# A change to a kernel

A Trainium2 kernel in raw Bass. Each change is traced through the code before it is run; then its result is given, and at the end why.

## The kernel

This version passes the check below. Parts that the changes do not touch are left out, as marked.

~~~python
import concourse.bass as bass
from concourse import mybir
from contextlib import ExitStack
def gnn_moe_layer_kernel(
    nc: bass.Bass,
    x: bass.AP,
    src: bass.AP,
    dst: bass.AP,
    edge_weight: bass.AP,
    gnn_W: bass.AP,
    gnn_bias: bass.AP,
    gamma: bass.AP,
# ... lines 13 to 18 left out
    b2: bass.AP,
    h_table: bass.AP,
    edge_list: bass.AP,
    out: bass.AP,
):
    fp32 = mybir.dt.float32
    fp16 = mybir.dt.float16
    bf16 = mybir.dt.bfloat16
    i32 = mybir.dt.int32
# ... lines 28 to 30 left out
    AX = mybir.AxisListType
    ds = bass.ds
    P = 128
    N, D = x.shape
    E = src.shape[0]
    NE, _, HID = W1.shape
    KD = D // P
    KH = HID // P
    NT = -(-N // P)
    PAD = NT * P - N
    EPS = 1e-5
    WSCALE = 64.0
    GC = 4
    NG = 4
    TC = GC * NG
    COLS = E // P
    LEFT = E - COLS * P
# ... lines 48 to 54 stand in the diff
    QC = 4
    QROWS = QC * P
    MAXQ = E // QROWS + 1 + NT
    SLOTS = 32
# ... lines 59 to 61 left out
    assert BLK == SLOTS and -(-MAXQ // RQ) + 1 <= edge_list.shape[0] // (BLK * P)
    assert QROWS == 512 and RQ == 8 and GQ == 2
    SB = 4
    NSB = (NT - 2) // SB
    assert NT == 2 + SB * NSB and NSB % 2 == 0
    NHC = NE * KH
    YPS = SB * NE + SB
    assert YPS % 3 == 0
    ctx = ExitStack()
    with ctx:
        ctx.enter_context(nc.allow_non_contiguous_dma(reason="small constants, one element per row"))
        def sb(name, shape, dt):
            return ctx.enter_context(nc.sbuf_tensor(name, shape, dt))
        def sem(name):
            return ctx.enter_context(nc.semaphore(name))
        chosen = sb("chosen", [P, GC, NB], fp32)
        w_high = sb("w_high", [P, CH], fp16)
        pos_f = sb("pos_f", [P, TC], fp32)
        pos_i = sb("pos_i", [P, TC], i32)
# ... lines 81 to 88 stand in the diff
        nch_f = sb("nch_f", [P, NB], fp32)
        ones_f = sb("ones_f", [P, P], fp32)
        start_f = sb("start_f", [P, NB + 1], fp32)
        start_i = sb("start_i", [P, NB + 1], i32)
        some_i = sb("some_i", [P, NB + 1], i32)
        gstart_i = sb("gstart_i", [P, NB + 1], i32)
        gahead_i = sb("gahead_i", [P, NB], i32)
        run_row = sb("run_row", [1, 1, NB], fp32)
        blocks_f = sb("blocks_f", [P, 1], fp32)
        blocks_i = sb("blocks_i", [P, 1], i32)
        blocks_n = sb("blocks_n", [P, 1], i32)
        ident = sb("ident", [P, P], fp32)
        iota_i = sb("iota_i", [P, P], i32)
        iota_h = sb("iota_h", [P, P], fp16)
        iota_b = sb("iota_b", [P, NB], bf16)
        ones_b = sb("ones_b", [P, P], bf16)
        before_b = sb("before_b", [P, P], bf16)
        zero_h = sb("zero_h", [1, 512], fp16)
        one_h = sb("one_h", [1, P], fp16)
        bias_f = sb("bias_f", [1, D], fp32)
        bias_hl = sb("bias_hl", [1, 2 * D], fp16)
# ... lines 110 to 114 left out
        b2_t = sb("b2_t", [P, SB, D], fp32)
        w_t = sb("w_t", [P, KD, D], fp32)
        w1h = sb("w1h", [P, NE, KD, HID], fp16)
# ... lines 118 to 132 left out
        row_id = [sb(f"row_id{j}", [P, SEG], i32) for j in range(BLK // SEG)]
        stage = sb("stage", [P, SLOTS * 2 * D], fp16)
        room = sb("room", [P, 4 * CH], fp32)
        acc = sb("acc", [P, 2, SB, D], fp32)
        xT = [sb(f"xT{i}", [P, KD, P], fp32) for i in range(2)]
        xTh = sb("xTh", [P, 2, KD, SB * P], fp16)
        xTl = sb("xTl", [P, 2, KD, SB * P], fp16)
        h32 = sb("h32", [P, 4, 512], fp32)
        hh = sb("hh", [P, 2, KH, 512], fp16)
        hl = sb("hl", [P, 2, KH, 512], fp16)
# ... lines 143 to 155 left out
        target = room[:, 0:SLOTS * P].bitcast(fp16)
        dst_i = room[:, 0:CH].bitcast(i32)
        wgt = room[:, CH:2 * CH]
        bucket = room[:, 2 * CH:3 * CH]
        row_in_tile = room[:, 3 * CH:4 * CH]
        src_i = h32[:, :, :].rearrange("p a b -> p (a b)")[:, 0:CH].bitcast(i32)
# ... lines 162 to 167 stand in the diff
        psA, psH, psY, psT, psM = bank[0], bank[2:4], [bank[4], bank[5], bank[1]], bank[6], bank[7]
        ps_count, ps_run = bank[2], bank[0:2]
        s_pad = sem("s_pad")
        s_edges = sem("s_edges")
        s_small = sem("s_small")
        s_b2z = sem("s_b2z")
        s_const = sem("s_const")
        s_constv = sem("s_constv")
# ... lines 176 to 186 stand in the diff
        s_ranks = sem("s_ranks")
        s_read = sem("s_read")
# ... lines 189 to 195 stand in the diff
        s_ln = sem("s_ln")
        s_own = sem("s_own")
        s_lntr = sem("s_lntr")
        s_lnt = sem("s_lnt")
# ... lines 200 to 233 left out
        def reached(eng, s, value, gate=True):
            if isinstance(value, int):
                if value > 0:
                    eng.wait_ge(s, value)
                return
            eng.wait_ge(s, value)
            if gate:
                eng.sem_inc(s_gate, 1)
        clear_v = edge_list.rearrange("(p a) c -> p (a c)", p=P)
        NCLR = clear_v.shape[1] // zeros_rec.shape[1]
        assert NCLR * zeros_rec.shape[1] == clear_v.shape[1]
# ... lines 245 to 248 left out
        @block.sync
        def _(sp):
            sp.wait_ge(s_pad, 3)
            for t, a in ((src_i, src), (dst_i, dst), (wgt, edge_weight)):
# ... lines 253 to 258 stand in the diff
                sp.dma_start(bet[:, k:k + 1], beta[k * P:(k + 1) * P].rearrange("(p c) -> p c", c=1)).then_inc(s_small, 16)
                sp.dma_start(wr_t[:, k, :], Wr[k * P:(k + 1) * P, :]).then_inc(s_small, 16)
                sp.dma_start(w_t[:, k, :], gnn_W[k * P:(k + 1) * P, :]).then_inc(s_small, 16)
            for e in range(NE):
                for m in range(KH):
                    sp.dma_start(b1_t[:, e * KH + m:e * KH + m + 1],
                                 b1[e, m * P:(m + 1) * P].rearrange("(p c) -> p c", c=1)).then_inc(s_small, 16)
            for q in range(SB):
                sp.dma_start(b2_t[32 * q:32 * q + NE, q, :], b2[:, :]).then_inc(s_small, 16)
            sp.dma_start(br_t[:, :], br.rearrange("(a n) -> a n", a=1)).then_inc(s_small, 16)
            sp.dma_start(bias_f[:, :], gnn_bias.rearrange("(a n) -> a n", a=1)).then_inc(s_small, 16)
            for n in range(2 * NE):
                e, second = n // 2, n % 2
                if n >= NWS:
                    sp.wait_ge(s_wlo, n - NWS + 1)
                w = (W2[e].rearrange("(k p) n -> p k n", p=P) if second
# ... lines 275 to 284 stand in the diff
            reached(sp, s_hhl, 1)
            sp.dma_start(h_table[0:P - PAD, :], hrow_hl[PAD:P, :]).then_inc(s_hst, 16)
            with sp.Fori(2, NT) as b:
                reached(sp, s_ln, b)
                sp.dma_start(xt[0][:, :], x[ds(b * P - PAD, P), :]).then_inc(s_xload, 16)
                reached(sp, s_hhl, b)
                sp.dma_start(h_table[ds((b - 1) * P - PAD, P), :], hrow_hl[:, :]).then_inc(s_hst, 16)
            reached(sp, s_hhl, NT)
# ... lines 293 to 300 stand in the diff
                             list_v[ds(b, 1), :, :].rearrange("b p n -> p (b n)")).then_inc(s_recl, 16)
            def relay(b):
                reached(sp, s_tgt, (b - 2) * RG)
                load_block(b + 1)
                reached(sp, s_recl, 16 * (b + 2))
                for k in range(SLOTS):
                    reached(sp, s_gat[k], 16 * (b + 1), gate=False)
                    if k % QC == QC - 1:
                        sp.sem_inc(s_gath, 1)
            load_block(0)
            sp.wait_ge(s_recl, 16)
            for b in range(3):
                relay(b)
            with sp.Fori(3, blocks) as b:
                relay(b)
        @block.gpsimd
        def _(pool):
            nc.gpsimd.memset(ident[:, :], 0.0).then_inc(s_const, 1)
            nc.gpsimd.memset(before_b[:, :], 1.0).then_inc(s_const, 1)
            nc.gpsimd.iota(iota_i[:, :], pattern=[[1, P]], base=0, channel_multiplier=0).then_inc(s_const, 1)
            pool.wait_ge(s_const, 3)
            nc.gpsimd.affine_select(out=ident[:, :], in_=ident[:, :], compare_op=ALU.not_equal, fill=1.0,
                                    base=0, pattern=[[-1, P]], channel_multiplier=1).then_inc(s_const, 1)
            nc.gpsimd.affine_select(out=before_b[:, :], in_=before_b[:, :], compare_op=ALU.is_gt, fill=0.0,
                                    base=0, pattern=[[1, P]], channel_multiplier=-1).then_inc(s_const, 1)
            for n in range(2 * NE):
                e, second = n // 2, n % 2
                hi = (w2h if second else w1h)[:, e, :, :].rearrange("p k n -> p (k n)")
# ... lines 329 to 349 stand in the diff
                reached(pool, s_gath, (b - 1) * RQ + (j + 1) * SEG // QC)
                first = ((b % RECB) * BLK + j * SEG) * 4
                nc.gpsimd.tensor_copy(row_id[j][:, :], rec[:, ds(first, SEG * 4)].rearrange(
                    "p (r c) -> p r c", c=4)[:, :, 0]).then_inc(s_ids, 1)
            def gather(b):
                reached(pool, s_recl, 16 * (b + 1))
                ids(b, 0)
                for j in range(BLK // SEG):
# ... lines 358 to 360 left out
                    for k in range(j * SEG, (j + 1) * SEG):
                        if k % QC == 0:
                            reached(pool, s_summed, b * RQ + k // QC + 1)
                        pool.indirect_dma_start(
                            out=stage[:, k * 2 * D:(k + 1) * 2 * D], out_offset=None, in_=h_table[:, :],
                            in_offset=bass.IndirectOffsetOnAxis(ap=row_id[j][:, k % SEG:k % SEG + 1], axis=0),
                        ).then_inc(s_gat[k], 16)
            gather(0)
            with pool.Fori(1, blocks) as b:
                gather(b)
        @block.scalar
        def _(act):
            for n in range(2 * NE):
# ... lines 374 to 391 stand in the diff
                        nc.scalar.activation(lnt[:, :, :].rearrange("p k n -> p (k n)"), psT[:, 0:KD * P],
                                             ACT.Copy).then_inc(s_lnt, 1)
                    if tile and g == 3:
                        reached(act, s_hmm, i + 1)
                        reached(act, s_hst, 16 * i)
# ... lines 397 to 407 stand in the diff
                act.dma_start(xt[par][:, :], x[ds(b * P - PAD, P), :]).then_inc(s_xl[par], 16)
            def transposed(b, par, spar, q):
                reached(act, s_tr, b + 1)
                reached(act, s_lgm, b - 1)
                reached(act, s_xTl, b - 1)
                for k in range(KD):
                    nc.scalar.activation(xT[par][:, k, :], psT[:, k * P:(k + 1) * P], ACT.Identity,
                                         scale=gam[:, k:k + 1], bias=bet[:, k:k + 1])
                for k in range(KD):
                    last = nc.scalar.activation(xTh[:, spar, k, q * P:(q + 1) * P], psT[:, k * P:(k + 1) * P],
                                                ACT.Identity, scale=gam[:, k:k + 1], bias=bet[:, k:k + 1])
                last.then_inc(s_xTh, 1)
            def gelus(f, e):
# ... lines 421 to 423 left out
                for m in range(KH):
                    reached(act, s_w1, n0 + m + 1)
                    reached(act, s_hl, n0 + m - 3)
                    nc.scalar.activation(h32[:, m, :], psH[m % 2][:, :], ACT.Gelu,
                                         scale=1.0 / WSCALE, bias=b1_t[:, e * KH + m:e * KH + m + 1])
                    nc.scalar.activation(hh[:, e % 2, m, :], psH[m % 2][:, :], ACT.Gelu,
                                         scale=1.0 / WSCALE,
# ... lines 431 to 434 left out
            def weights_T(f):
                reached(act, s_wtr, f + 1)
                nc.scalar.activation(wT[:, :], psM[:, P:2 * P], ACT.Copy).then_inc(s_wT, 1)
# ... lines 438 to 451 left out
            def store(f, fpar):
                reached(act, s_yadd, (f + 1) * YPS)
                if isinstance(f, int) and f == 0:
                    act.dma_start(out[0:P - PAD, :], acc[PAD:P, 0, 0, :]).then_inc(s_ost, 16)
                    act.dma_start(out[P - PAD:2 * P - PAD, :], acc[:, 0, 1, :]).then_inc(s_ost, 16)
# ... lines 457 to 460 left out
            act.wait_ge(s_hrow, NT)
            act.dma_start(xt[0][PAD:P, :], x[0:P - PAD, :]).then_inc(s_xl[0], 16)
            act.dma_start(xt[1][:, :], x[P - PAD:2 * P - PAD, :]).then_inc(s_xl[1], 16)
# ... lines 464 to 467 left out
            def pair(j, last):
                for h in range(2):
                    s, f = 2 * j + 1 + h, 2 * j + h
                    for q in range(SB):
                        b = 2 + (2 * j + h) * SB + q
                        more = not (last and h == 1 and q == SB - 1)
# ... lines 474 to 476 left out
            with act.Fori(1, NSB // 2 - 1) as j:
# ... lines 478 to 484 left out
        def _(dve):
            nc.vector.memset(src_i[:, COLS:CH], N).then_inc(s_pad, 1)
            nc.vector.memset(dst_i[:, COLS:CH], 0).then_inc(s_pad, 1)
            nc.vector.memset(wgt[:, COLS:CH], 0.0).then_inc(s_pad, 1)
# ... lines 489 to 497 stand in the diff
            nc.vector.memset(one_h[:, :], 1.0)
            nc.vector.memset(start_f[:, 0:1], 0.0)
            nc.vector.memset(acc[:, 0, :, :].rearrange("p q d -> p (q d)"), 0.0)
# ... lines 501 to 503 left out
            nc.vector.memset(ix[:, :, :].rearrange("p q n -> p (q n)"), 0)
            nc.vector.memset(wfull[:, :, :].rearrange("p q n -> p (q n)"), 0.0)
            dve.wait_ge(s_const, 3)
# ... lines 507 to 512 stand in the diff
            def then(ins):
                own[0] += 1
                ins.then_inc(s_prep, 1)
                dve.wait_ge(s_prep, own[0])
            dve.wait_ge(s_edges, 16 * 6)
            then(nc.vector.tensor_scalar(src_i[:, :], src_i[:, :], PAD, None, ALU.add))
            row_bits, bucket_bits = row_in_tile[:, :].bitcast(i32), bucket[:, :].bitcast(i32)
            then(nc.vector.tensor_scalar(row_bits, src_i[:, :], P - 1, None, ALU.bitwise_and))
# ... lines 521 to 547 stand in the diff
            then(nc.vector.tensor_tensor_scan(start_f[:, 1:NB + 1], ones_f[:, 0:NB], nch_f[:, :], 0.0,
                                              ALU.mult, ALU.add))
            then(nc.vector.tensor_copy(start_i[:, :], start_f[:, :]))
            then(nc.vector.tensor_scalar(run_row[0:1, 0, :], start_f[0:1, 0:NB], float(QROWS), None, ALU.mult))
            then(nc.vector.tensor_scalar(blocks_i[:, :], start_f[:, NT:NT + 1], float(RQ - 1), None, ALU.add))
            then(nc.vector.tensor_scalar(blocks_n[:, :], blocks_i[:, :], 3, None, ALU.logical_shift_right))
            then(nc.vector.tensor_scalar(some_i[:, :], start_f[:, :], float(GQ - 1), None, ALU.add))
            then(nc.vector.tensor_scalar(gstart_i[:, :], some_i[:, :], 1, None, ALU.logical_shift_right))
            then(nc.vector.tensor_scalar(some_i[:, :], start_f[:, :], float(RQ), None, ALU.add))
            then(nc.vector.tensor_scalar(some_i[:, :], some_i[:, :], 1, None, ALU.logical_shift_right))
            then(nc.vector.tensor_tensor(gahead_i[:, :], some_i[:, 0:NB], gstart_i[:, 1:NB + 1], ALU.min))
            dve.sem_inc(s_tables, 1)
            def normalise(out_ap, in_ap, s, base, twice=False):
# ... lines 561 to 563 left out
                reached(dve, s, base + 2, gate=False)
                if twice:
                    nc.vector.tensor_scalar(ve[:, :], mv[:, 1:2], 1.0 + EPS, EPS * EPS, ALU.mult, ALU.add).then_inc(s, 1)
                else:
                    nc.vector.tensor_scalar(ve[:, :], mv[:, 1:2], EPS, None, ALU.add).then_inc(s, 1)
                reached(dve, s, base + 3, gate=False)
                nc.vector.tensor_scalar(rs[:, :].bitcast(i32), ve[:, :].bitcast(i32), -0.5, float(0x5F3759DF),
                                        ALU.mult, ALU.add).then_inc(s, 1)
                nc.vector.tensor_scalar(vh[:, :], ve[:, :], -0.5, None, ALU.mult).then_inc(s, 1)
                for k in range(3):
                    reached(dve, s, base + 5 + 2 * k, gate=False)
                    nc.vector.scalar_tensor_tensor(rq[:, :], rs[:, :], rs[:, 0:1], vh[:, :], ALU.mult,
                                                   ALU.mult).then_inc(s, 1)
                    reached(dve, s, base + 6 + 2 * k, gate=False)
                    nc.vector.scalar_tensor_tensor(rs[:, :], rq[:, :], 1.5, rs[:, :], ALU.add,
# ... lines 579 to 584 stand in the diff
                nc.vector.tensor_copy(run_row[0:1, 0, :],
                                      ps_run[g % 2][0:1, GC * NB:(GC + 1) * NB]).then_inc(s_run, 1)
                for c in range(GC):
                    last = nc.vector.scalar_tensor_tensor(
                        chosen[:, c, :], ps_run[g % 2][:, c * NB:(c + 1) * NB], 1.0, onehot[:, g, c, :], ALU.mult, ALU.mult,
                        accum_out=pos_f[:, g * GC + c:g * GC + c + 1])
                last.then_inc(s_read, 1)
            def split_row(n):
# ... lines 593 to 605 stand in the diff
                        reached(dve, s_lntr, i)
                        normalise(zb[0][:, :], xt[0][:, :], s_own, OWN * i).then_inc(s_ln, 1)
                reached(dve, s_read, (i + 1) * NG, gate=False)
                nc.vector.tensor_copy(pos_i[:, :], pos_f[:, :]).then_inc(s_pos, 1)
                reached(dve, s_pos, 5 * i + 1, gate=False)
                nc.vector.tensor_scalar(pos_a[:, :], pos_i[:, :], -BLK * P, None, ALU.bitwise_and).then_inc(s_pos, 1)
                nc.vector.tensor_scalar(pos_b[:, :], pos_i[:, :], P - 1, 5, ALU.bitwise_and,
                                        ALU.logical_shift_left).then_inc(s_pos, 1)
                nc.vector.tensor_scalar(pos_c[:, :], pos_i[:, :], 7, BLK - 1, ALU.logical_shift_right,
                                        ALU.bitwise_and).then_inc(s_pos, 1)
                reached(dve, s_pos, 5 * i + 4, gate=False)
# ... lines 617 to 631 stand in the diff
                at = (g % RG) * (GQ * QC * 2 * P)
                field = (g % (RECB * RG)) * (GQ * QC * 4)
                for c in range(GQ * QC):
                    for part in range(2):
                        last = nc.vector.tensor_scalar(
                            target[:, ds(at + (2 * c + part) * P, P)], iota_h[:, :],
                            rec[:, ds(field + 4 * c + 1, 1)], rec[:, ds(field + 4 * c + 2 + part, 1)],
                            ALU.is_equal, ALU.mult)
                last.then_inc(s_tgt, 1)
            def table(t, b, biggest):
                return dve.value_load(t[0:1, ds(b, 1)], min_val=0, max_val=biggest)
            def ahead(b, k):
                first, end = table(gstart_i, b, MAXQ), table(gahead_i, b, MAXQ)
                with dve.If(first + k < end):
                    if k < 2:
                        target_rows(first + k)
                    else:
                        with dve.Fori(first + k, end) as g:
                            target_rows(g)
            def rest(b):
                first, end = table(gahead_i, b, MAXQ), table(gstart_i, b + 1, MAXQ)
                with dve.If(first < end):
                    with dve.Fori(first, end) as g:
                        target_rows(g)
            def epilogue(b, par, spar, q, loads, s):
                rows = acc[:, spar, q, :]
                reached(dve, s_agg, b + 1, gate=False)
                reached(dve, s_xl[par], 16 * loads, gate=False)
                if not isinstance(s, int) or s > 1:
                    reached(dve, s_ost, 16 * s, gate=False)
                nc.vector.tensor_tensor(rows, xt[par][:, :], psA[:, 0:D], ALU.add).then_inc(s_own3, 1)
                reached(dve, s_own3, OWN3 * b + 1, gate=False)
                nc.vector.tensor_tensor(rows, rows, psA[:, D:2 * D], ALU.add).then_inc(s_x1, 1)
                reached(dve, s_x1, b + 1, gate=False)
                reached(dve, s_tr, b - 1, gate=False)
                normalise(zb[par][:, :], rows, s_own3, OWN3 * b + 1, twice=True).then_inc(s_z, 1)
            def x_low(b, par, spar, q):
                reached(dve, s_xTh, b + 1, gate=False)
                nc.vector.tensor_tensor(xTl[:, spar, :, q * P:(q + 1) * P], xT[par][:, :, :],
                                        xTh[:, spar, :, q * P:(q + 1) * P], ALU.subtract).then_inc(s_xTl, 1)
# ... lines 672 to 678 left out
            def finalise(s):
                base = 8 * s
                reached(dve, s_top, 2 * (SB * s + 2), gate=False)
                nc.vector.tensor_tensor(diff[:, :], mx[:, :, 1], mx[:, :, 0], ALU.subtract).then_inc(s_diff, 1)
                nc.vector.tensor_copy(ixf[:, :, :], ix[:, :, 0:2]).then_inc(s_fin, 1)
                reached(dve, s_exp, s + 1, gate=False)
                nc.vector.tensor_scalar(den[:, :], ex[:, :], 1.0, WSCALE, ALU.add, ALU.mult).then_inc(s_fin, 1)
# ... lines 686 to 688 left out
                nc.vector.tensor_tensor(tw[:, :, 1], ex[:, :], tw[:, :, 0], ALU.mult).then_inc(s_fin, 1)
                for k, eq in enumerate((eq0, eq1)):
                    nc.vector.tensor_tensor(eq[:, :, :], iota8[:, :, :], ixf[:, :, k:k + 1].to_broadcast([P, SB, NE]),
                                            ALU.is_equal).then_inc(s_fin, 1)
                reached(dve, s_fin, base + 6, gate=False)
                for k, eq in enumerate((eq0, eq1)):
                    nc.vector.tensor_tensor(eq[:, :, :], eq[:, :, :], tw[:, :, k:k + 1].to_broadcast([P, SB, NE]),
                                            ALU.mult).then_inc(s_fin, 1)
                reached(dve, s_fin, base + 8, gate=False)
                reached(dve, s_wtr, s, gate=False)
                nc.vector.tensor_tensor(wfull[:, :, 0:NE], eq0[:, :, :], eq1[:, :, :], ALU.add).then_inc(s_wf, 1)
            def h_low(f, e):
                for m in range(KH):
                    reached(dve, s_hh, f * NHC + e * KH + m + 1, gate=False)
                    nc.vector.tensor_tensor(hl[:, e % 2, m, :], h32[:, m, :], hh[:, e % 2, m, :],
                                            ALU.subtract).then_inc(s_hl, 1)
            def add_b2(f, fpar):
                reached(dve, s_wf, f + 1, gate=False)
                for q in range(SB):
                    reached(dve, s_y, f * YPS + q + 1, gate=False)
                    nc.vector.tensor_tensor(acc[:, fpar, q, :], acc[:, fpar, q, :], psY[q % 3][:, 0:D],
                                            ALU.add).then_inc(s_yadd, 1)
            def add_expert(f, fpar, e):
                for q in range(SB):
# ... lines 713 to 715 left out
                    nc.vector.scalar_tensor_tensor(acc[:, fpar, q, :], psY[(SB + e * SB + q) % 3][:, 0:D], wfull[:, q, e:e + 1],
                                                   acc[:, fpar, q, :], ALU.mult, ALU.add).then_inc(s_yadd, 1)
            def step(s, q, f, spar, b, loads, more=True):
# ... lines 719 to 739 left out
                if b is not None:
                    top2(b, q)
                if f is not None and q == SB - 1:
                    add_expert(f, 1 - spar, 2 * q + 1)
# ... lines 744 to 749 stand in the diff
            for q in range(2):
                step(0, q, None, 0, q, 1)
            def pair(j, last):
                for h in range(2):
                    for q in range(SB):
                        b = 2 + (2 * j + h) * SB + q
                        step(2 * j + 1 + h, q, 2 * j + h, 1 - h, b, 2 + 4 * j + 2 * h + q // 2,
                             not (last and h == 1 and q == SB - 1))
            pair(0, False)
            with dve.Fori(1, NSB // 2 - 1) as j:
                pair(j, False)
            pair(NSB // 2 - 1, True)
            for q in range(SB):
                step(None, q, NSB, 1, None, None, False)
        @block.tensor
        def _(pe):
# ... lines 766 to 788 stand in the diff
                    copies = ps[:, 0:(GC + 1) * NB].rearrange("p (c b) -> p c b", b=NB)
                    nc.tensor.matmul(copies, ones_f[0:1, 0:P], run_row[0:1, :, :].to_broadcast([1, GC + 1, NB]),
                                     start=True, stop=False)
                    for c in range(GC):
                        n = GC - c
                        nc.tensor.matmul(copies[:, c + 1:, :], ones_b[:, :],
                                         onehot[:, g, c:c + 1, :].to_broadcast([P, n, NB]), start=False, stop=False)
                    nc.tensor.matmul(ps[:, 0:NG_B], before_b[:, :], flat[g], start=False,
                                     stop=True).then_inc(s_ranks, 1)
                    if tile and g == 1:
                        reached(pe, s_ln, i + 1)
                        reached(pe, s_lnt, i)
                        for k in range(KD):
                            last = nc.tensor.transpose(psT[:, k * P:(k + 1) * P], zb[0][:, k * P:(k + 1) * P], ident[:, :])
                        last.then_inc(s_lntr, 1)
                    if tile and g == 2:
                        reached(pe, s_lnt, i + 1)
                        reached(pe, s_hrow, i)
                        for k in range(KD):
                            last = nc.tensor.matmul(psM[:, 0:D], lnt[:, k, :], w_t[:, k, :], start=(k == 0),
                                                    stop=(k == KD - 1))
                        last.then_inc(s_hmm, 1)
            pe.wait_ge(s_small, 16 * NSMALL)
            turn(0, True)
            with pe.Fori(1, NT) as i:
                turn(i, True)
            with pe.Fori(NT, TURNS) as i:
                turn(i, False)
            pe.wait_ge(s_bias, 3)
            pe.wait_ge(s_wlo, 2 * NE)
            pe.wait_ge(s_hrow, NT)
            pe.wait_ge(s_read, TURNS * NG)
            pe.sem_inc(s_summed, RQ)
            def chunks(b):
                reached(pe, s_x1, b)
                nc.tensor.matmul(psA[:, :], one_h[:, :], bias_hl[:, :], start=True, stop=False)
                lo_t = pe.value_load(start_i[0:1, ds(b, 1)], min_val=0, max_val=MAXQ)
                hi_t = pe.value_load(start_i[0:1, ds(b + 1, 1)], min_val=1, max_val=MAXQ)
                with pe.Fori(lo_t, hi_t) as t:
                    reached(pe, s_tgt, t // GQ + 1)
                    at, rows = (t % RQ) * (QC * 2 * P), (t % RQ) * (QC * 2 * D)
                    for c in range(QC):
                        nc.tensor.matmul(psA[:, :], target[:, ds(at + 2 * c * P, P)],
                                         stage[:, ds(rows + 2 * c * D, 2 * D)], start=False, stop=False)
                        last = nc.tensor.matmul(psA[:, 0:D], target[:, ds(at + (2 * c + 1) * P, P)],
                                                stage[:, ds(rows + 2 * c * D, D)], start=False, stop=False)
                    last.then_inc(s_summed, 1)
                nc.tensor.matmul(psA[:, :], zero_h[:, 0:P], zero_h[:, :], start=False,
                                 stop=True).then_inc(s_agg, 1)
            def transposes(b, par):
                reached(pe, s_z, b + 1)
                reached(pe, s_xTh, b)
                for k in range(KD):
                    last = nc.tensor.transpose(psT[:, k * P:(k + 1) * P], zb[par][:, k * P:(k + 1) * P], ident[:, :])
                last.then_inc(s_tr, 1)
            def logits(b, par):
# ... lines 845 to 847 left out
                for k in range(KD):
                    last = nc.tensor.matmul(psM[:, 0:NE], xT[par][:, k, :], wr_t[:, k, :], start=False,
                                            stop=(k == KD - 1))
                last.then_inc(s_lgm, 1)
            def hidden(f, fpar, e):
                for m in range(KH):
                    reached(pe, s_hh, f * NHC + e * KH + m - 1)
                    col = slice(m * P, (m + 1) * P)
                    for k in range(KD):
                        wh, wl = w1h[:, e, k, col], w1l[:, e, k, col]
                        xh, xl = xTh[:, fpar, k, :], xTl[:, fpar, k, :]
                        for n, (a, c) in enumerate(((wh, xh), (wh, xl), (wl, xh))):
                            last = nc.tensor.matmul(psH[m % 2][:, :], a, c, start=(k == 0 and n == 0),
                                                    stop=(k == KD - 1 and n == 2))
                    last.then_inc(s_w1, 1)
            def expert(f, e):
                reached(pe, s_hl, f * NHC + (e + 1) * KH)
                for q in range(SB):
                    reached(pe, s_yadd, f * YPS + SB + e * SB + q - 2)
                    rows = slice(q * P, (q + 1) * P)
                    for m in range(KH):
                        ah, al = hh[:, e % 2, m, rows], hl[:, e % 2, m, rows]
                        for n, (a, c) in enumerate(((ah, w2h), (ah, w2l), (al, w2h))):
                            last = nc.tensor.matmul(psY[(SB + e * SB + q) % 3][:, 0:D], a, c[:, e, m, :], start=(m == 0 and n == 0),
                                                    stop=(m == KH - 1 and n == 2))
                    last.then_inc(s_y, 1)
# ... lines 874 to 916 left out
def kernel(**inputs):
# ... lines 918 to 930 left out
    edge_list = nc.dram_tensor("edge_list", (66 * 4096, 4), f32).ap()
# ... lines 932 to 935 left out
~~~

## The check

Each version is built for the chip and then run in the instruction-level simulator with its race detector on. The run must end, and the outputs must be finite and agree with the reference within bounds. A version can fail by a data race, a semaphore race, a deadlock, NaN or inf, wrong values, a read of memory that it has not written, or a refusal by the build. The simulator fills memory that was never written with NaN and refuses most reads of bytes that still belong to an earlier tile.

## Change 1, to the kernel above

~~~diff
--- before.py
+++ after.py
@@ -48,7 +48,7 @@
     TURNS = -(-(COLS + (LEFT > 0)) // TC)
     CH = TURNS * TC
     NB = NT + 2
-    assert NB * GC <= 512 and NT < TURNS and PAD > 0
+    assert NB * GC <= 512 and NT < TURNS - 2 and NT % 2 == TURNS % 2 == 0 and PAD > 0
     BLK = 32
     SEG = 8
     RECB = 4
@@ -81,8 +81,11 @@
         pos_a = sb("pos_a", [P, TC], i32)
         pos_b = sb("pos_b", [P, TC], i32)
         pos_c = sb("pos_c", [P, TC], i32)
-        list_row = [sb(f"list_row{g}", [P, GC], i32) for g in range(NG)]
-        record = [sb(f"record{g}", [P, GC, 4], fp32) for g in range(NG)]
+        list_row = [[sb(f"list_row{t}_{g}", [P, GC], i32) for g in range(NG)] for t in range(2)]
+        record = [[sb(f"record{t}_{g}", [P, GC, 4], fp32) for g in range(NG)] for t in range(2)]
+        bucket_h = sb("bucket_h", [P, CH], fp16)
+        bucket_no = sb("bucket_no", [P, NB], fp32)
+        cnt_part = sb("cnt_part", [P, NB], fp32)
         cnt_f = sb("cnt_f", [P, NB], fp32)
         cnt_i = sb("cnt_i", [P, NB], i32)
         nch_i = sb("nch_i", [P, NB], i32)
@@ -162,6 +165,8 @@
         zeros_rec = hh[:, :, :, :].rearrange("p a b c -> p (a b c)").bitcast(fp32)[:, 0:1056]
         onehot = hl[:, :, :, :].rearrange("p a b c -> p (a b c)").bitcast(bf16)[:, 0:TC * NB].rearrange(
             "p (g c b) -> p g c b", g=NG, c=GC)
+        compared = hl[:, :, :, :].rearrange("p a b c -> p (a b c)")[:, 0:2 * CH].rearrange(
+            "p (n c) -> p n c", n=2)
         wstage = stage[:, :].bitcast(fp32).rearrange("p (a b) -> p a b", b=KD * HID)
         NWS = wstage.shape[1]
         bank = [ctx.enter_context(nc.psum_tensor(f"bank{i}", [P, 512], fp32)) for i in range(8)]
@@ -176,11 +181,10 @@
         s_wload = [sem(f"s_wload{i}") for i in range(NWS)]
         s_whi = sem("s_whi")
         s_wlo = sem("s_wlo")
-        s_wtmp = sem("s_wtmp")
         s_bias = sem("s_bias")
         s_prep = sem("s_prep")
         s_oh = sem("s_oh")
-        s_ohused = sem("s_ohused")
+        s_cntp = sem("s_cntp")
         s_counted = sem("s_counted")
         s_tables = sem("s_tables")
         s_run = sem("s_run")
@@ -189,7 +193,7 @@
         s_pos = sem("s_pos")
         s_row = sem("s_row")
         s_rec = sem("s_rec")
-        s_scat = [sem(f"s_scat{g}") for g in range(NG)]
+        s_scat = [[sem(f"s_scat{t}_{g}") for g in range(NG)] for t in range(2)]
         s_clear = sem("s_clear")
         s_zt = sem("s_zt")
         s_xload = sem("s_xload")
@@ -253,6 +257,10 @@
                 sp.dma_start(t[:, 0:COLS], a[0:COLS * P].rearrange("(p c) -> p c", p=P)).then_inc(s_edges, 16)
                 sp.dma_start(t[0:LEFT, COLS:COLS + 1],
                              a[COLS * P:E].rearrange("(p c) -> p c", c=1)).then_inc(s_edges, 16)
+            sp.wait_ge(s_zt, 1)
+            for i in range(NCLR):
+                w_ = zeros_rec.shape[1]
+                sp.dma_start(clear_v[:, i * w_:(i + 1) * w_], zeros_rec[:, :]).then_inc(s_clear, 16)
             sp.wait_ge(s_b2z, 1)
             for k in range(KD):
                 sp.dma_start(gam[:, k:k + 1], gamma[k * P:(k + 1) * P].rearrange("(p c) -> p c", c=1)).then_inc(s_small, 16)
@@ -275,10 +283,6 @@
                      else W1[e].rearrange("(k p) n -> p k n", p=P))
                 dst_w = wstage[:, n % NWS, :].rearrange("p (k n) -> p k n", k=KH if second else KD)
                 sp.dma_start(dst_w, w).then_inc(s_wload[n % NWS], 16)
-            sp.wait_ge(s_zt, 1)
-            for i in range(NCLR):
-                w_ = zeros_rec.shape[1]
-                sp.dma_start(clear_v[:, i * w_:(i + 1) * w_], zeros_rec[:, :]).then_inc(s_clear, 16)
             sp.dma_start(xt[0][PAD:P, :], x[0:P - PAD, :]).then_inc(s_xload, 16)
             reached(sp, s_ln, 1)
             sp.dma_start(xt[0][:, :], x[P - PAD:2 * P - PAD, :]).then_inc(s_xload, 16)
@@ -293,8 +297,9 @@
             sp.dma_start(h_table[(NT - 1) * P - PAD:N, :], hrow_hl[:, :]).then_inc(s_hst, 16)
             sp.wait_ge(s_tables, 1)
             blocks = sp.value_load(blocks_n[0:1, 0:1], min_val=-(-NT // RQ), max_val=-(-MAXQ // RQ))
-            for g in range(NG):
-                sp.wait_ge(s_scat[g], 16 * GC * TURNS)
+            for t in range(2):
+                for g in range(NG):
+                    sp.wait_ge(s_scat[t][g], 16 * GC * (TURNS // 2))
             list_v = edge_list.rearrange("(b p r) c -> b p (r c)", p=P, r=BLK)
             def load_block(b):
                 sp.dma_start(rec[:, ds((b % RECB) * BLK * 4, BLK * 4)],
@@ -329,21 +334,22 @@
                 lo = (w2l if second else w1l)[:, e, :, :].rearrange("p k n -> p (k n)")
                 slot = wstage[:, n % NWS, :]
                 pool.wait_ge(s_whi, n + 1)
-                nc.gpsimd.tensor_scalar(slot, slot, WSCALE, None, ALU.mult).then_inc(s_wtmp, 1)
-                pool.wait_ge(s_wtmp, n + 1)
                 nc.gpsimd.tensor_tensor(lo, slot, hi, ALU.subtract).then_inc(s_wlo, 1)
             pool.wait_ge(s_clear, 16 * NCLR)
-            def scatter(i):
+            def scatter(i, par):
                 for g in range(NG):
                     reached(pool, s_row, (i * NG + g) + 1)
                     reached(pool, s_rec, (i * NG + g) + 1)
                     for c in range(GC):
                         pool.indirect_dma_start(
-                            out=edge_list[:, :], out_offset=bass.IndirectOffsetOnAxis(ap=list_row[g][:, c:c + 1], axis=0),
-                            in_=record[g][:, c, :], in_offset=None).then_inc(s_scat[g], 16)
-            scatter(0)
-            with pool.Fori(1, TURNS) as i:
-                scatter(i)
+                            out=edge_list[:, :],
+                            out_offset=bass.IndirectOffsetOnAxis(ap=list_row[par][g][:, c:c + 1], axis=0),
+                            in_=record[par][g][:, c, :], in_offset=None).then_inc(s_scat[par][g], 16)
+            scatter(0, 0)
+            scatter(1, 1)
+            with pool.Fori(1, TURNS // 2) as j:
+                scatter(2 * j, 0)
+                scatter(2 * j + 1, 1)
             blocks = pool.value_load(blocks_n[0:1, 0:1], min_val=-(-NT // RQ), max_val=-(-MAXQ // RQ))
             pool.wait_ge(s_hst, 16 * NT)
             def ids(b, j):
@@ -374,18 +380,21 @@
                 e, second = n // 2, n % 2
                 hi = (w2h if second else w1h)[:, e, :, :].rearrange("p k n -> p (k n)")
                 act.wait_ge(s_wload[n % NWS], 16 * (n // NWS + 1))
-                nc.scalar.activation(hi, wstage[:, n % NWS, :], ACT.Copy, scale=WSCALE).then_inc(s_whi, 1)
+                nc.scalar.activation(hi, wstage[:, n % NWS, :], ACT.Copy, scale=WSCALE)
+                nc.scalar.activation(wstage[:, n % NWS, :], wstage[:, n % NWS, :], ACT.Copy,
+                                     scale=WSCALE).then_inc(s_whi, 1)
             act.wait_ge(s_small, 16 * NSMALL)
             nc.scalar.activation(bias_hl[0:1, 0:D], bias_f[:, :], ACT.Copy).then_inc(s_bias, 1)
             act.wait_ge(s_tables, 1)
-            def turn(i, tile):
+            def turn(j, par, tile):
+                i = 2 * j + par
                 for g in range(NG):
-                    reached(act, s_scat[g], 16 * GC * i)
+                    reached(act, s_scat[par][g], 16 * GC * j)
                     col = ds(i * TC + g * GC, GC)
-                    nc.scalar.activation(record[g][:, :, 0], dst_i[:, col], ACT.Copy)
-                    nc.scalar.activation(record[g][:, :, 1], row_in_tile[:, col], ACT.Copy)
-                    nc.scalar.activation(record[g][:, :, 2], w_high[:, col], ACT.Copy)
-                    nc.scalar.activation(record[g][:, :, 3], wgt[:, col], ACT.Copy).then_inc(s_rec, 1)
+                    nc.scalar.activation(record[par][g][:, :, 0], dst_i[:, col], ACT.Copy)
+                    nc.scalar.activation(record[par][g][:, :, 1], row_in_tile[:, col], ACT.Copy)
+                    nc.scalar.activation(record[par][g][:, :, 2], w_high[:, col], ACT.Copy)
+                    nc.scalar.activation(record[par][g][:, :, 3], wgt[:, col], ACT.Copy).then_inc(s_rec, 1)
                     if tile and g == 1:
                         reached(act, s_lntr, i + 1)
                         reached(act, s_hmm, i)
@@ -397,11 +406,14 @@
                         reached(act, s_hhl, i)
                         nc.scalar.activation(hrow_hl[:, 0:D], psM[:, 0:D], ACT.Copy)
                         nc.scalar.activation(hrow[:, :], psM[:, 0:D], ACT.Copy).then_inc(s_hrow, 1)
-            turn(0, True)
-            with act.Fori(1, NT) as i:
-                turn(i, True)
-            with act.Fori(NT, TURNS) as i:
-                turn(i, False)
+            turn(0, 0, True)
+            turn(0, 1, True)
+            with act.Fori(1, NT // 2) as j:
+                turn(j, 0, True)
+                turn(j, 1, True)
+            with act.Fori(NT // 2, TURNS // 2) as j:
+                turn(j, 0, False)
+                turn(j, 1, False)
             act.wait_ge(s_tables, 1)
             def load_x(b, par):
                 reached(act, s_x1, b - 1)
@@ -489,9 +501,11 @@
             nc.vector.memset(b2_t[:, :, :].rearrange("p q d -> p (q d)"), 0.0).then_inc(s_b2z, 1)
             nc.vector.memset(zeros_rec[:, :], 0.0)
             nc.vector.memset(xt[0][:, :], 0.0)
-            for g in range(NG):
-                last = nc.vector.memset(record[g][:, :, :].rearrange("p c r -> p (c r)"), 0.0)
+            for t in range(2):
+                for g in range(NG):
+                    last = nc.vector.memset(record[t][g][:, :, :].rearrange("p c r -> p (c r)"), 0.0)
             last.then_inc(s_zt, 1)
+            nc.vector.memset(cnt_part[:, :], 0.0)
             nc.vector.memset(ones_b[:, :], 1.0)
             nc.vector.memset(ones_f[:, :], 1.0)
             nc.vector.memset(zero_h[:, :], 0.0)
@@ -507,6 +521,7 @@
             nc.vector.tensor_copy(iota_h[:, :], iota_i[:, :])
             for q in range(SB):
                 nc.vector.tensor_copy(iota8[:, q, :], iota_i[:, 0:NE])
+            nc.vector.tensor_copy(bucket_no[:, :], iota_i[:, 0:NB])
             nc.vector.tensor_copy(iota_b[:, :], iota_i[:, 0:NB]).then_inc(s_constv, 1)
             dve.wait_ge(s_constv, 1)
             own = [0]
@@ -521,27 +536,23 @@
             then(nc.vector.tensor_copy(row_in_tile[:, :], row_bits))
             then(nc.vector.tensor_scalar(bucket_bits, src_i[:, :], 7, None, ALU.logical_shift_right))
             then(nc.vector.tensor_copy(bucket[:, :], bucket_bits))
+            then(nc.vector.tensor_copy(bucket_h[:, :], bucket[:, :]))
+            UNROLL = 14
+            assert NT % UNROLL == 0 and UNROLL % 2 == 0
+            def count(n):
+                for u in range(UNROLL):
+                    k = n * UNROLL + u
+                    reached(dve, s_cntp, k - 1, gate=False)
+                    nc.vector.tensor_scalar(compared[:, u % 2, :], bucket_h[:, :], bucket_no[:, ds(k, 1)], 0.0,
+                                            ALU.is_equal, ALU.add,
+                                            accum_out=cnt_part[:, ds(k, 1)]).then_inc(s_cntp, 1)
+            count(0)
+            with dve.Fori(1, NT // UNROLL) as n:
+                count(n)
             then(nc.vector.tensor_copy(w_high[:, :], wgt[:, :]))
             then(nc.vector.tensor_tensor(wgt[:, :], wgt[:, :], w_high[:, :], ALU.subtract))
-            dve.wait_ge(s_bias, 1)
-            nc.vector.tensor_tensor(bias_hl[0:1, D:2 * D], bias_f[:, :], bias_hl[0:1, 0:D],
-                                    ALU.subtract).then_inc(s_bias, 1)
-            b2_all = b2_t[:, :, :].rearrange("p q d -> p (q d)")
-            nc.vector.tensor_scalar(b2_all, b2_all, WSCALE, None, ALU.mult).then_inc(s_bias, 1)
-            def build(i, g, used):
-                reached(dve, used, (i - 1) * NG + g + 1, gate=False)
-                for c in range(GC):
-                    last = nc.vector.tensor_scalar(onehot[:, g, c, :], iota_b[:, :],
-                                                   bucket[:, ds(i * TC + g * GC + c, 1)], None, ALU.is_equal)
-                last.then_inc(s_oh, 1)
-            for g in range(NG):
-                build(0, g, s_ohused)
-            with dve.Fori(1, TURNS) as i:
-                for g in range(NG):
-                    build(i, g, s_ohused)
             dve.wait_ge(s_counted, 1)
-            then(nc.vector.tensor_reduce(cnt_f[:, :], ps_count[:, 0:GC * NB].rearrange("p (c b) -> p b c", c=GC),
-                                         AX.X, ALU.add))
+            then(nc.vector.tensor_copy(cnt_f[:, :], ps_count[:, 0:NB]))
             then(nc.vector.tensor_scalar(cnt_i[:, :], cnt_f[:, :], float(QROWS - 1), None, ALU.add))
             then(nc.vector.tensor_scalar(nch_i[:, :], cnt_i[:, :], 9, None, ALU.logical_shift_right))
             then(nc.vector.tensor_scalar(nch_f[:, :], nch_i[:, :], 1.0, None, ALU.max))
@@ -579,6 +590,12 @@
                                                    ALU.mult).then_inc(s, 1)
                 reached(dve, s, base + OWN, gate=False)
                 return nc.vector.tensor_scalar(out_ap, in_ap, mv[:, 0:1], rs[:, 0:1], ALU.subtract, ALU.mult)
+            def build(i, g):
+                reached(dve, s_ranks, (i - 1) * NG + g + 1, gate=False)
+                for c in range(GC):
+                    last = nc.vector.tensor_scalar(onehot[:, g, c, :], iota_b[:, :],
+                                                   bucket[:, ds(i * TC + g * GC + c, 1)], None, ALU.is_equal)
+                last.then_inc(s_oh, 1)
             def select(i, g):
                 reached(dve, s_read, i * NG + g, gate=False)
                 reached(dve, s_ranks, i * NG + g + 1, gate=False)
@@ -593,13 +610,15 @@
                 reached(dve, s_hrow, n + 1, gate=False)
                 nc.vector.tensor_tensor(hrow_hl[:, D:2 * D], hrow[:, :], hrow_hl[:, 0:D],
                                         ALU.subtract).then_inc(s_hhl, 1)
-            def turn(i, tile):
-                build(i, 0, s_ranks)
+            def turn(j, par, tile, last=False):
+                i = 2 * j + par
                 for g in range(NG):
                     if g + 1 < NG:
-                        build(i, g + 1, s_ranks)
+                        build(i, g + 1)
+                    elif not last:
+                        build(i + 1, 0)
                     select(i, g)
-                    if tile and g == 2 and not isinstance(i, int):
+                    if tile and g == 2 and not (isinstance(i, int) and i == 0):
                         split_row(i - 1)
                     if tile and g == 0:
                         reached(dve, s_xload, 16 * (i + 1))
@@ -617,15 +636,21 @@
                 nc.vector.tensor_tensor(pos_b[:, :], pos_b[:, :], pos_c[:, :], ALU.bitwise_or).then_inc(s_pos, 1)
                 reached(dve, s_pos, 5 * i + 5, gate=False)
                 for g in range(NG):
-                    reached(dve, s_scat[g], 16 * GC * i, gate=False)
-                    nc.vector.tensor_tensor(list_row[g][:, :], pos_a[:, g * GC:(g + 1) * GC],
+                    reached(dve, s_scat[par][g], 16 * GC * j, gate=False)
+                    nc.vector.tensor_tensor(list_row[par][g][:, :], pos_a[:, g * GC:(g + 1) * GC],
                                             pos_b[:, g * GC:(g + 1) * GC], ALU.bitwise_or).then_inc(s_row, 1)
-            turn(0, True)
-            with dve.Fori(1, NT) as i:
-                turn(i, True)
+            build(0, 0)
+            turn(0, 0, True)
+            turn(0, 1, True)
+            with dve.Fori(1, NT // 2) as j:
+                turn(j, 0, True)
+                turn(j, 1, True)
             split_row(NT - 1)
-            with dve.Fori(NT, TURNS) as i:
-                turn(i, False)
+            with dve.Fori(NT // 2, TURNS // 2 - 1) as j:
+                turn(j, 0, False)
+                turn(j, 1, False)
+            turn(TURNS // 2 - 1, 0, False)
+            turn(TURNS // 2 - 1, 1, False, last=True)
             def target_rows(g):
                 reached(dve, s_gath, GQ * (g + 1), gate=False)
                 reached(dve, s_summed, GQ * (g + 1), gate=False)
@@ -744,6 +769,11 @@
                 if b is not None and q == (1 if f is None else SB - 1):
                     finalise(s)
             dve.wait_ge(s_recl, 16)
+            dve.wait_ge(s_bias, 1)
+            nc.vector.tensor_tensor(bias_hl[0:1, D:2 * D], bias_f[:, :], bias_hl[0:1, 0:D],
+                                    ALU.subtract).then_inc(s_bias, 1)
+            b2_all = b2_t[:, :, :].rearrange("p q d -> p (q d)")
+            nc.vector.tensor_scalar(b2_all, b2_all, WSCALE, None, ALU.mult).then_inc(s_bias, 1)
             dve.wait_ge(s_rec, TURNS * NG)
             for k in range(3):
                 ahead(0, k)
@@ -766,23 +796,14 @@
             pe.wait_ge(s_constv, 1)
             flat = [onehot[:, g, :, :].rearrange("p c b -> p (c b)") for g in range(NG)]
             NG_B = GC * NB
-            nc.tensor.matmul(ps_count[:, 0:NG_B], zero_h[:, 0:P], zero_h[:, 0:NG_B], start=True, stop=False)
-            def count(i):
-                for g in range(NG):
-                    reached(pe, s_oh, i * NG + g + 1)
-                    nc.tensor.matmul(ps_count[:, 0:NG_B], ones_b[:, :], flat[g], start=False,
-                                     stop=False).then_inc(s_ohused, 1)
-            count(0)
-            with pe.Fori(1, TURNS) as i:
-                count(i)
-            nc.tensor.matmul(ps_count[:, 0:NG_B], zero_h[:, 0:P], zero_h[:, 0:NG_B], start=False,
+            pe.wait_ge(s_cntp, NT)
+            nc.tensor.matmul(ps_count[:, 0:NB], ones_f[:, :], cnt_part[:, :], start=True,
                              stop=True).then_inc(s_counted, 1)
-            GROUPS = TURNS * NG
             pe.wait_ge(s_tables, 1)
             def turn(i, tile):
                 for g in range(NG):
                     group = i * NG + g
-                    reached(pe, s_oh, GROUPS + group + 1)
+                    reached(pe, s_oh, group + 1)
                     reached(pe, s_run, group)
                     reached(pe, s_read, group - 1)
                     ps = ps_run[g % 2]
~~~

### Trace

1. Hunks in order.
- Assert: NT and TURNS even, NT < TURNS-2.
- `list_row`, `record`, `s_scat` doubled by parity; new `bucket_h` (fp16), `bucket_no`, `cnt_part`.
- `compared`: an fp16 view of `hl`, the same bytes as `onehot`.
- `s_wtmp`, `s_ohused` removed; `s_cntp` added.
- SP: clearing DMAs moved earlier; final waits on `s_scat[t][g]`.
- Pool: scaling of `slot` removed; `scatter(i, par)`.
- ACT: second activation scales `wstage` in place; `turn(j, par, tile)`.
- DVE: new memsets, `bucket_no` copy, `count(n)` with `accum_out`; `cnt_f` copied from `ps_count`; `build` moved; lookahead `build(i + 1, 0)`; bias and `b2` work moved after `s_recl`.
- PE: one counting matmul into bank 2; `s_oh` wait loses the `GROUPS` offset.

2. Sizes. `edge_list` has 66 blocks of 4096 rows, so ceil(MAXQ/8)+1 <= 66 and MAXQ <= 520. N and E are not printed. NT = 2+4·NSB with NSB even gives NT ≡ 2 mod 8; `NT % 14 == 0` then allows 42 or 98, and `NB * GC <= 512` allows both. With N near 12500, NT = 98 and NB = 100. `src_i` fits in 2048 words of `h32`, so CH <= 2048. `compared` needs 2·CH <= 2·KH·512 fp16 elements; `h32[:, m, :]` with four rows and the wait `n0 + m - 3` suggest KH = 4, 4096 elements, which holds 2·CH. The parity of TURNS cannot be confirmed, because E is not printed. New SBUF: 2·CH bytes (at most 4 KiB), 800 B and about 320 B; the total cannot be formed.

3. ACT weight conversion. The new pair:
`nc.scalar.activation(hi, wstage[...], ACT.Copy, scale=WSCALE)` with no increment, then
`nc.scalar.activation(wstage[...], wstage[...], ACT.Copy, scale=WSCALE).then_inc(s_whi, 1)`.
The first reads the slot; the second writes the same slot with no wait between: a same-engine write-after-read. Is it ordered? The Trainium skill, "PSUM — Partial Sum Buffer", states that the ScalarE queue is strict FIFO. The Trainium skill, "VectorE: DVE Perf Modes", names read-after-write as the measured same-engine hazard and says nothing of write-after-read. So the start order is fixed, but no semaphore joins the read to the write.
The kernel's own habits bear on this. `count` waits on `s_cntp >= k - 1` only to guard a same-engine write-after-write on `compared[:, u % 2]`; `select` waits `s_read >= i*NG+g` for the same kind of reuse of `chosen`; `x_low`-style tile reuse is always guarded. Same-engine hazards other than read-after-write are being guarded elsewhere, and this pair has no guard. For n = 0 it occurs on every schedule. Pool reading `hi` after `s_whi` relies on the second instruction's completion covering the first, as with `last.then_inc`. The suspicion stays open as a race on `wstage`.

4. Is there a counter-example in `normalise`? The first `scalar_tensor_tensor` writes `rq` and reads `rs`; the second writes `rs` after a wait at `base + 6 + 2k`. The next writes `rq` after `base + 5 + 2k`, which covers the earlier read. In the DVE `turn`, `pos_i` is rewritten after `s_read`, raised by later DVE instructions than its readers. In the ACT `turn`, `record` is rewritten after `s_scat`. In `finalise`, `eq` is rewritten after `s_fin`. No printed line shows an unguarded same-engine write-after-read like step 3.

5. `cnt_part` and `bucket_no`. `memset(cnt_part)` and the `bucket_no` copy precede `iota_b ... then_inc(s_constv, 1)` and `dve.wait_ge(s_constv, 1)`, so both are complete before `count`. `bucket_h` is written under `then`, which waits. Buckets up to 99 are exact in fp16. The scalar `bucket_no[:, ds(k, 1)]` is fp32 in SBUF, legal on DVE.

6. `count`: k = 0, 1 have no wait; k = 2 waits for 1, so the writer of slot 0 is done; k = 97 waits for 96. PE waits `s_cntp >= 98`, then sums partitions: fp32 `ones_f` [128,128] by `cnt_part` [128,100] into bank 2. Columns 98 and 99 are zero from the memset. Padding edges have src = N+PAD = NT·128, bucket NT, now uncounted: `nch_f` is clamped to 1 and only `start_f[NT]` places them, so positions are unchanged for buckets up to NT. `then(tensor_copy(w_high...))` follows; `cnt_f` waits on `s_counted`.

7. `compared` against `onehot`. The last `count` write precedes several `then` waits and the `s_counted` chain; `build(0, 0)` comes after. Nothing reads `compared`. Closed by `dve.wait_ge(s_counted, 1)`.

8. `build` lookahead. `s_oh` order: (0,0), (0,1), (0,2), (0,3), (1,0)…, one per group, matching `group + 1`. `build(1,0)` is issued at g = 3 of turn 0 and waits `s_ranks >= 1`, the PE's last read of `onehot[:, 0]`. `select(0,0)`, which also reads it, finished earlier: `select(0,1)` waited `s_read >= 1`. Deadlock? PE group 1 needs `s_oh` 2, `s_run` 1; `build(0,1)` waits −2 (skipped), then `select(0,0)` needs only group 0. `build(1,1)` waits `s_ranks >= 2`, already met by `select(0,1)`. The last turn skips the lookahead: total TURNS·4. With loop registers i >= 2, no wait value is negative. `split_row(0)` now runs at i = 1 as an int, as required.

9. Parity buffers. Turn (j, par) waits `s_scat[par][g] >= 64j`; each scatter of that parity adds 4·16 = 64. The next increments on that semaphore need `s_row` and `s_rec` from this turn, so the value stops at 64j. SP waits 64·TURNS/2 on each. The memsets of `record` come before `s_zt`, then SP's waits, `s_small`, and ACT's `act.wait_ge(s_small, ...)`; ACT also waits `s_tables`. Counts agree.

10. Clearing DMAs: guarded by `s_zt`; Pool still waits `s_clear` before scattering. `zeros_rec` aliases `hh`, written only much later.

11. Moved bias block. `s_bias`: ACT 1, DVE 2 and 3; PE waits 3 before `chunks`. DVE reaches it after `s_recl >= 16`, which needs only scatters and `s_hst`, none depending on PE past its turns. `b2_t` is loaded under `s_small`, which ACT waited for before raising `s_bias`. No cycle.

12. Weighing. Counts, parity waits and the lookahead close. Values stay right if the ACT pair completes in order. The open item is the in-place scaling of `wstage` straight after an unsynchronised read on ScalarE, met at n = 0 on every schedule; whether it is treated as unordered rests on same-engine rules that the Trainium skill does not say for write-after-read, and streaming in queue order with the read ahead makes it likely benign. Steps 3 and 4 leave it as the riskiest access, closed only by the FIFO order of the ACT queue and `.then_inc(s_whi, 1)` on the later instruction. Smaller risks are SBUF space and the asserts on TURNS. The forecast is a pass by a narrow margin, with a race on `wstage` as the first alternative.

Verdict before the run: it passes the check (chance of passing: 52 in 100).

### Result

The version failed with a data race.

~~~text
RaceCondition: Single-core race (core 0)
READ(before_b) without proper synchronization with prior op WRITE(before_b) which is Pool instruction #10, but this READ is only synchronized with Pool instructions through #8.
Prior Instruction I-410 :  PL TensorScalarAffineSelect out=[dt.bfloat16@before_b_set:[[128, 128], [1, 128]]] in=[R[Pool_zero], dt.bfloat16@before_b_set:[[128, 128], [1, 128]]] base=0 pattern=[[1, 128]] channel_multiplier=-1 compare_op=AluOpType.is_gt fill_value=nan  update:S[s_const]++1
Current Instruction I-38415 :  PE Matmult out=[dt.float32@bank0_set:[[512, 128], [1, 400]]] in=[dt.bfloat16@hl_set:[[4096, 128], [1, 400]], dt.bfloat16@before_b_set:[[128, 128], [1, 128]]] start_tensor_calc=False stop_tensor_calc=True tile_size=(128, 128) tile_position=(0, 0)  update:S[s_ranks]++1
~~~

## Trying a fix

The message names Pool #10, the `affine_select` that finishes `before_b` and raises `s_const` to 5. The PE matmul that raises `s_ranks` reads it, ordered only after Pool #8, the `iota` behind `dve.wait_ge(s_const, 3)`. PE waits only on `s_constv`, `s_cntp` and `s_tables`. Before the change `s_tables` followed `dve.wait_ge(s_bias, 1)`, which followed ACT's weight loop, SP's `s_wload` refills and Pool's `s_wlo`, all issued after #10. Moving the bias block behind `s_recl` cut that chain. `ident`, finished by Pool #9 at `s_const` 4 and read by the transposes, lost the same cover. PE needs its own wait for all 5 increments; at its start one wait serves both readers, whereas restoring the early `s_bias` wait would undo the move.

~~~diff
--- before.py
+++ after.py
@@ -795,4 +795,5 @@
         def _(pe):
             pe.wait_ge(s_constv, 1)
+            pe.wait_ge(s_const, 5)
             flat = [onehot[:, g, :, :].rearrange("p c b -> p (c b)") for g in range(NG)]
             NG_B = GC * NB
~~~

The wait counts three first increments plus two `affine_select` increments, so it orders both constants before every PE read. Pool raises all five without waiting on PE, so no cycle arises, and increments 4 and 5 follow Pool's own wait for 3, which keeps DVE's wait safe. No space or semaphore is added. The remaining risk is a second fault hidden later: another access that leaned on the early `s_bias` chain, the parity buffers, or the moved bias block. Chance of passing: 82 in 100.

The patched version passed the check.

The run confirms the cure for `before_b`; no chip ran the patched version. The counting matmul, which does not read `before_b`, now also starts after Pool's fifth increment, so that overlap is given up. Three statements are false: "`ident` … lost the same cover" (it stays ordered through `s_wlo`, `s_xload` and `s_ln`), "PE waits only on" three semaphores (`s_small` and `s_oh` also precede the read), and "all issued after #10" (ACT's first `NWS` conversions wait for nothing from Pool; the chain runs through the later ones).

## Why change 1 failed

The deciding rule is the check's own: a read on one engine needs a semaphore chain from the write on another. The old chain held only because the weight loads outnumber the slots (likely 16 against `NWS` = 8), so that SP waits on Pool. The Trainium skill, "Trainium Architecture — The Big Picture", calls unsynchronised access a real hazard: an early read would find the memset's ones and give wrong ranks; whether timing allows that on a chip is not run.

The trace in hindsight. Step 11 went wrong. It checked the moved block for counts and cycles, ending "No cycle", and never asked what `dve.wait_ge(s_bias, 1)` ordered at its old place beyond `bias_hl` and `b2_t`. No step visited `before_b`, although the printed code shows five increments of `s_const` and a wait for 3 only.

Step 11 also says `s_recl` "needs only scatters and `s_hst`"; the printed SP waits ahead of `load_block(0)` are on `s_pad`, `s_zt`, `s_b2z`, `s_wlo`, `s_ln`, `s_hhl`, `s_tables` and `s_scat`, and SP only increments `s_hst`.

Steps 3 and 12 ranked the in-place scaling of `wstage` as the riskiest access. The patched version keeps it, so the check accepts it; its behaviour on a chip is not run.

To carry over. When a wait is moved later or removed in raw Bass, list every buffer read or written after its old position, on this engine and on those that it signals, constants set up by another engine included, and rebuild the semaphore chain from each earlier access that conflicts. A semaphore whose final count no printed line waits for may point to an ordering that was only indirect.
